# A change to a kernel

A Trainium2 kernel in raw Bass. Each change is traced through the code before it is run; then its result is given, and at the end why.

## The inputs

From the reference program:

~~~python
kernel_name = 'mk_adaln_d1_jaxref_r8_e7e124'
~~~

The reference program's inputs, by name, type and shape:

~~~text
L0_attn_hidden_states: float32 [8, 256, 128]
L0_attn_ln1_g: float32 [128]
L0_attn_ln1_b: float32 [128]
L0_attn_wq: float32 [128, 128]
L0_attn_bq: float32 [128]
L0_attn_wk: float32 [128, 128]
L0_attn_bk: float32 [128]
L0_attn_wv: float32 [128, 128]
L0_attn_bv: float32 [128]
L0_attn_wproj: float32 [128, 128]
L0_attn_bproj: float32 [128]
L0_attn_ln2_g: float32 [128]
L0_attn_ln2_b: float32 [128]
L0_attn_w1: float32 [128, 512]
L0_attn_b1: float32 [512]
L0_attn_w2: float32 [512, 128]
L0_attn_b2: float32 [128]
L0_ffn_Wg: float32 [8, 128, 128]
L0_ffn_Wu: float32 [8, 128, 128]
L0_ffn_Wd: float32 [8, 128, 128]
L0_ffn_Wr: float32 [128, 8]
L0_ffn_temperature: float32 [1]
L0_c: float32 [8, 128]
L0_wmod: float32 [128, 768]
~~~

## The kernel

This version passes the check below. Parts that the changes do not touch are left out, as marked.

~~~python
from contextlib import ExitStack
import concourse.bass as bass
from concourse import mybir
from concourse.alu_op_type import AluOpType as ALU
F32 = mybir.dt.float32
BF16 = mybir.dt.bfloat16
F32R = mybir.dt.float32r
ACT = mybir.ActivationFunctionType
AX_X = mybir.AxisListType.X
P = 128
B, S, D = 8, 256, 128
TPB = S // P
NT = B * TPB
NH, HD = 16, 8
H2 = NH // 2
WIN = 64
# ... lines 17 to 23 left out
FF = 4
E = 8
GT = 4
NG = NT // GT
GW = GT * P
LAG = 6
PIECES = 4
EPS = 1e-5
SCALE = float(HD) ** -0.5
CA, SA, GA, GB = range(4)
# ... lines 34 to 38 left out
def build(nc, x, wqkvp, w1, w2, wg, wu, wd, wr, temp, c_t, wmod, cols, rows, ident, alpha, vmask,
          earlier, out):
    ctx = ExitStack()
    def sb(name, shape, dt=F32):
        return ctx.enter_context(nc.sbuf_tensor(name, shape, dt))
    def sem(name):
        return ctx.enter_context(nc.semaphore(name))
# ... lines 46 to 49 left out
    def after(s, n):
        return (max(n, 0) if isinstance(n, int) else n) + ahead_by.get(s.name, 0)
    def apart(eng):
        eng.sem_inc(waits_met, 1)
    def ds(i, n):
        return slice(i, i + n) if isinstance(i, int) else bass.ds(i, n)
    with ctx:
        wa = sb("wa", [P, 4, D])
        w1s = sb("w1s", [P, FF, P])
        w2s = sb("w2s", [P, FF, D])
        wgs = sb("wgs", [P, E, P])
# ... lines 61 to 66 left out
        wms = sb("wms", [P, 6, D])
        col = sb("col", [P, 7 + FF])
        row = sb("row", [P, 2, D])
# ... lines 70 to 79 left out
        modb = sb("modb", [P, B, 4, D])
        modt = sb("modt", [P, 2, B])
        xs = sb("xs", [P, NT, D])
        res = sb("res", [P, NT, D])
        st = sb("st", [P, GT, 6])
        mv = sb("mv", [P, GT, 2])
        ve = sb("ve", [P, GT])
        rs = sb("rs", [P, GT])
        xh = sb("xh", [P, TPB, D])
        h1 = sb("h1", [P, TPB, D])
        x1h = sb("x1h", [P, TPB, D])
# ... lines 91 to 101 left out
        ctxn = sb("ctxn", [P, 2, 2, D])
        ctxt = sb("ctxt", [P, S])
        xh2 = [sb(f"xh2{i}", [P, GT, D]) for i in range(2)]
        h2t = sb("h2t", [P, NT * P])
        resb = sb("resb", [P, GT, D])
# ... lines 107 to 112 stand in the diff
        fin = sb("fin", [P, GT, D])
        with ExitStack() as attention:
            vb = [attention.enter_context(nc.sbuf_tensor(f"vb{i}", [P, 2, NH, 2, 2, VC], F32)) for i in range(2)]
# ... lines 116 to 119 left out
        gt = sb("gt", [P, FF, GW])
# ... lines 121 to 128 left out
        bk += [ctx.enter_context(nc.psum_tensor(f"bank{i}", [P, 512], F32)) for i in range(4, 8)]
        (psv, pst), (w0b, w1b) = bk[4:6], bk[6:8]
        scr = nc.dram_tensor("stack_scratch", [B, 2, TERMS, P, LINE], BF16, kind="Internal").ap()
# ... lines 132 to 138 stand in the diff
        warm_ready = sem("warm_ready")
        sc_step, sc_exp = sem("sc_step"), sem("sc_exp")
        scb_ready = sem("scb_ready")
        mod_done = sem("mod_done")
        mod_ready = sem("mod_ready")
# ... lines 144 to 160 left out
        pv_done = sem("pv_done")
        pvs_ready, pt_done = sem("pvs_ready"), sem("pt_done")
        norm_step = sem("norm_step")
# ... lines 164 to 170 stand in the diff
        w2_done = sem("w2_done")
        resb_ready = sem("resb_ready")
        comb_step = sem("comb_step")
        ln3_step, ln3_root = sem("ln3_step"), sem("ln3_root")
        t3_done, h3t_ready = sem("t3_done"), sem("h3t_ready")
        h3rest_ready = sem("h3rest_ready")
        wpart_ready, wrest_ready = sem("wpart_ready"), sem("wrest_ready")
# ... lines 178 to 185 left out
        ahead = [att_ready, ctxt_ready, proj_done, ctx_done, norm_step, exp_done, pv_done, pvs_ready, pt_done,
                 h2t_ready, t2_done]
        for s in ahead:
            counts_from(s, 1)
        counts_from(out_stored, 16)
        def finish(eng, g):
            eng.wait_ge(acc_step, after(acc_step, GT * E * (g + 1)))
            eng.wait_ge(out_stored, after(out_stored, 16 * g))
            gb = modb[:, ds(2 * g, 2), GB:GB + 1, :].broadcast_to([P, 2, TPB, D])
            eng.tensor_tensor(fin[:].rearrange("p (b k) d -> p b k d", b=2),
# ... lines 196 to 201 stand in the diff
        @block.sync
        def _(sp):
            def write_parts(b):
                sp.wait_ge(parts_step, after(parts_step, 3 * (b + 1)))
                parts = parts_of[b % 2]
                for t0, n, k, src in ((0, 3, 0, parts[:, 0:1, 0, :].broadcast_to([P, 3, LINE])),
                                      (3, 2, 0, parts[:, 1:2, 0, :].broadcast_to([P, 2, LINE])),
# ... lines 209 to 212 left out
                    dst = scr[b, k].rearrange("t p n -> p t n")
                    sp.dma_start(dst[:, t0:t0 + n, :], src).then_inc((q_written, k_written)[k][b % 2], 16)
            def read_stack(b, k, stack, written, ready):
                sp.wait_ge(written[b % 2], after(written[b % 2], 48 * (b // 2 + 1)))
                rows_of = scr[b, k].rearrange("t (d h) n -> (t d) h n", h=NH)
                for r in range(2):
                    sp.dma_start(stack[64 * r:64 * r + ROWS], rows_of[:, H2 * r:H2 * r + H2, :]).then_inc(ready, 16)
            def read_stacks(b):
                n = b % DEEP
                if b >= DEEP:
                    sp.wait_ge(b_done, after(b_done, 8 * (b - DEEP + 1)))
                read_stack(b, 0, qst[n][0], q_written, stack_ready[n])
                read_stack(b, 1, kst[n], k_written, stack_ready[n])
            def write_mrow(b, hf):
                sp.wait_ge(mt_ready, after(mt_ready, 2 * b + hf + 1))
                for par in range(2):
                    r, at = 64 * par + ROWS, 16 * par
                    sp.dma_start(qst[b % DEEP][hf][r:r + 2, :, 32 * hf:32 * hf + S],
# ... lines 231 to 233 left out
            sp.dma_start(xs[:, 0:TPB], x_v[:, 0:TPB]).then_inc(x_first, 16)
            sp.dma_start(cts[:], c_t).then_inc(c_loaded, 16)
            sp.dma_start(wms[:], wmod.rearrange("p (c d) -> p c d", c=6)).then_inc(c_loaded, 16)
            for dst, src in ((idf, ident), (col, cols),
                             (row, rows.rearrange("o (r d) -> o r d", r=2).broadcast_to([P, 2, D])),
                             (alph, alpha), (vmsk, vmask)):
                sp.dma_start(dst[:], src).then_inc(small_loaded, 16)
            sp.dma_start(xs[:, TPB:2 * TPB], x_v[:, TPB:2 * TPB]).then_inc(x_second, 16)
            sp.dma_start(wa[:], wqkvp.rearrange("p (c d) -> p c d", c=4)).then_inc(wa_loaded, 16)
            sp.dma_start(xs[:, 2 * TPB:NT], x_v[:, 2 * TPB:NT]).then_inc(x_rest, 16)
            sp.wait_ge(warm_ready, after(warm_ready, 1))
            for n in range(DEEP):
                for par in range(2):
                    r = 64 * par + ROWS
                    sp.dma_start(kst[n][r:r + 2], ones[0:2 * H2 * LINE // S]).then_inc(ones_ready, 16)
                for r, count in ((ROWS, 14), (ROWS + 14, 2)):
                    sp.dma_start(qst[n][0][r:r + count], ones[0:count * H2 * LINE // S]).then_inc(ones_ready, 16)
            sp.wait_ge(ones_ready, after(ones_ready, 16 * 4 * DEEP))
# ... lines 252 to 255 left out
            write_mrow(0, 0)
            write_mrow(0, 1)
# ... lines 258 to 270 stand in the diff
                if b + 1 < B:
                    write_mrow(b + 1, 0)
                if b + 3 < B:
# ... lines 274 to 281 stand in the diff
            with sp.Fori(0, NG) as g:
                sp.wait_ge(fin_step, after(fin_step, 2 * g + 2))
                apart(sp)
                sp.dma_start(out_v[:, ds(GT * g, GT)], fin[:]).then_inc(out_stored, 16)
            sp.wait_ge(out_stored, after(out_stored, 16 * NG))
        @block.tensor
        def _(pe):
# ... lines 289 to 315 left out
            def scores_a(b, pair):
                if pair == 0:
                    pe.wait_ge(stack_ready[b % DEEP], after(stack_ready[b % DEEP], 64 * (b // DEEP + 1)))
                elif pair == 2:
                    pe.wait_ge(odd_ready[b % DEEP], after(odd_ready[b % DEEP], 1 * (b // DEEP + 1)))
                pe.wait_ge(max_done, after(max_done, 4 * b + pair))
                eo, sel, n = pair // 2, pair % 2, b % DEEP
                for h2 in range(H2):
                    for half, at in spans(eo, sel):
                        for par in range(2):
                            rows_ = slice(64 * par, 64 * par + ROWS)
                            m = pe.matmul(psa[WIN * half:WIN * half + WIN, par, WIN * h2:WIN * h2 + WIN],
                                          qst[n][eo][rows_, h2, at:at + WIN], kst[n][rows_, h2, at:at + WIN],
                                          start=True, stop=True)
                            if h2 == H2 - 1 and half == 1:
                                m.then_inc(a_done, 1)
# ... lines 332 to 345 left out
            def transpose_m(b, hf):
                pe.wait_ge(mp_step, after(mp_step, 4 * b + 2 * hf + 2))
                pe.wait_ge(norm_step, after(norm_step, 3 * (2 * b + hf - 2)))
# ... lines 349 to 352 left out
            def probs_v(b, pair):
# ... lines 354 to 364 left out
                                          vb[n][:, eo, H2 * par + h2, sel, :, :], prob[:, par, h2, sel, :],
                                          start=True, stop=True)
                m.then_inc(pv_done, 1)
            def turn_sums(b, eo):
                pe.wait_ge(pvs_ready, after(pvs_ready, 2 * b + eo + 1))
                pe.wait_ge(mt_ready, after(mt_ready, min(2 * b + eo + 3, 2 * B)))
                for k in range(4):
                    m = pe.transpose(pst[:, k * P:(k + 1) * P], pvs[:, k, :], idf[:])
                m.then_inc(pt_done, 1)
            def gather_context(b):
                pe.wait_ge(norm_step, after(norm_step, 6 * (b + 1)))
                for eo in range(2):
                    for half in range(2):
                        at = 32 * eo + WIN * half
                        dst = w1b[:, at:at + 2 * P].rearrange("p (s q) -> p s q", s=2)[:, :, 0:WIN]
                        m = pe.matmul(dst, ctxn[:, eo, half, :], idf[:], start=(eo == half == 0), stop=True,
# ... lines 381 to 388 left out
            def turn_tokens(g):
                pe.wait_ge(xh2_ready, after(xh2_ready, g + 1))
# ... lines 391 to 394 left out
                for k in range(GT):
                    m = pe.transpose(bk[g % 2][:, k * P:(k + 1) * P], xh2[g % 2][:, k, :], idf[:])
                m.then_inc(t2_done, 1)
            def first(g, c):
                pe.wait_ge(h2t_ready, after(h2t_ready, g + 1))
                if g:
                    pe.wait_ge(gelu_done, after(gelu_done, FF * (g - 1) + c + 1))
                elif c < 2:
                    pe.wait_ge(exp_done, after(exp_done, 4 * B))
                elif c == 2:
                    pe.wait_ge(norm_step, after(norm_step, 6 * B))
                pe.matmul(bk[2 + c][:], w1s[:, c, :], h2t[:, GW * g:GW * (g + 1)], start=True, stop=True
                          ).then_inc(w1_done, 1)
            for s in ahead:
# ... lines 409 to 429 left out
            pe.wait_ge(mod_ready, after(mod_ready, 4))
# ... lines 431 to 434 left out
            pe.wait_ge(mod_ready, after(mod_ready, 10))
# ... lines 436 to 445 left out
            pe.wait_ge(mod_ready, after(mod_ready, 2 * B))
            scores_a(0, 0)
            project_qk(2)
            scores_a(0, 1)
            keep_busy(6)
            transpose_m(0, 0)
            scores_a(0, 2)
            scores_a(0, 3)
# ... lines 454 to 456 left out
            def half_step(b, eo):
                ahead, prep, later = b + 1 < B, b + 3 < B, b + 4 < B
# ... lines 459 to 464 left out
                if ahead:
                    scores_a(b + 1, 2 * eo)
                if b or eo:
                    turn_sums(b - 1 + eo, 1 - eo)
                if eo == 0:
                    if b and prep:
                        pe.wait_ge(att_ready, after(att_ready, b - 1))
                        project_qk(b + 3)
                    if not ahead:
                        turn_tokens(0)
                elif ahead:
# ... lines 476 to 478 left out
                    project_v(b + 1, 1)
                else:
# ... lines 481 to 490 stand in the diff
                    else:
                        if prep:
                            pe.wait_ge(qk_ready, after(qk_ready, 4 * (b + 4)))
                        gather_context(b - 1)
                else:
# ... lines 496 to 500 left out
                    if not ahead:
                        turn_tokens(2)
                probs_v(b, 2 * eo + 1)
                if ahead:
                    transpose_m(b + 1, eo)
# ... lines 506 to 512 stand in the diff
            pe.wait_ge(att_ready, after(att_ready, B - 1))
            gather_context(B - 1)
            first(0, 2)
            project_out(B - 1)
            def second(g, c):
                if c == 0 and g:
                    pe.wait_ge(comb_step, after(comb_step, 3 * g - 2))
                pe.wait_ge(gelu_done, after(gelu_done, FF * g + c + 1))
                for k in range(GT):
                    m = pe.matmul(bk[6][:, k * P:(k + 1) * P], gt[:, c, k * P:(k + 1) * P], w2s[:, c, :],
                                  start=(c == 0 and k == 0), stop=(c == FF - 1), skip_group_check=True)
                m.then_inc(w2_done, 1)
            def turn_normed(g, bank):
                pe.wait_ge(ln3_step, after(ln3_step, 13 * (g + 1)))
                if g < 2:
                    pe.wait_ge(h2t_ready, after(h2t_ready, NG))
                for k in range(GT):
                    m = pe.transpose(bank[:, k * P:(k + 1) * P], xh2[g % 2][:, k, :], idf[:])
# ... lines 531 to 536 stand in the diff
                m.then_inc(router_done, 1)
            def by_parts(bank, w, g, e):
                tokens, tokens_rest = h3part[:, ds(GW * g, GW)], h3rest[:, ds(GW * g, GW)]
# ... lines 540 to 550 left out
            def down(u, e):
                pe.wait_ge(hh_ready, after(hh_ready, u + 1))
                pe.wait_ge(acc_step, after(acc_step, GT * (u - 1)))
                for k in range(GT):
# ... lines 555 to 558 left out
            for g in range(NG):
                for c in range(FF):
                    if g < NG - 1:
                        first(g + 1, c)
                    second(g, c)
                    if c == 2 and g == NG - 1:
                        router(1)
                if g == 0:
                    turn_tokens(NG - 1)
                elif g < NG - 1:
# ... lines 569 to 576 stand in the diff
                if u == 1:
                    turn_normed(NG - 2, bk[4])
                elif u == 3:
                    router(NG - 2)
                elif u == E + 3:
                    turn_normed(NG - 1, bk[6])
                elif u == E + 5:
                    router(NG - 1)
        @block.scalar
        def _(act):
            def copy_mod(b, bank):
                act.wait_ge(mod_done, after(mod_done, b + 1))
                act.activation(modb[:, ds(b, 1), CA, :], bank[:, 0:D], ACT.Identity, bias=1.0).then_inc(mod_ready, 1)
                act.activation(modb[:, ds(b, 1), SA:, :], bank[:, D:4 * D], ACT.Copy).then_inc(mod_ready, 1)
# ... lines 591 to 617 left out
            def copy_v(b):
# ... lines 619 to 621 left out
                for eo in range(2):
                    for half in range(2):
                        p = slice(WIN * half, WIN * half + WIN)
                        src = w0b[p, 2 * P * eo:2 * P * (eo + 1)].rearrange("p (s h d) -> p s h d", s=2, d=HD)
                        dst = vb[n][p, eo, :, :, half, 0:HD].rearrange("p h s d -> p s h d")
                        act.activation(dst, src, ACT.Copy).then_inc(v_ready, 1)
# ... lines 628 to 668 left out
            def step(b):
                ahead, prep, later = b + 1 < B, b + 3 < B, b + 4 < B
# ... lines 671 to 675 left out
                if not ahead:
# ... lines 677 to 684 left out
                if ahead:
# ... lines 686 to 691 left out
                if not ahead:
# ... lines 693 to 696 left out
            def copy_h3t(g, bank):
                act.wait_ge(t3_done, after(t3_done, g + 1))
                for j in range(2):
                    b = 2 * g + j
                    for dst in (h3t[:, S * b:S * (b + 1)], h3part[:, S * b:S * (b + 1)]):
# ... lines 702 to 708 stand in the diff
                act.wait_ge(gate_done, after(gate_done, u + 1))
                act.wait_ge(hh_ready, after(hh_ready, u - 1))
                act.activation(sg[e % 2][:], bk[e % 2][:], ACT.Silu).then_inc(silu_done, 1)
            for g in range(NG):
                for c in range(FF):
                    if g == 0 and c == 2:
                        copy_ctxt(B - 1)
                    act.wait_ge(w1_done, after(w1_done, FF * g + c + 1))
                    act.wait_ge(w2_done, after(w2_done, FF * (g - 1) + c + 1))
# ... lines 718 to 724 stand in the diff
                    if g == 3 and c == 3:
                        copy_h3t(1, bk[1])
                    if g == 1 and c == 1:
                        copy_h2t(NG - 1)
                if g == 2:
                    copy_h3t(0, bk[0])
            def routing_exps(part, j):
                tiles = slice(*ROUTED[part])
                act.wait_ge(rt_step, after(rt_step, RT_ALL * part + (RT_DIST if j else 1)))
                for dst, factor in ((2, -1.0 / 0.1), (3, -1.0 / 0.3)) if j else ((1, -1.0),):
                    act.activation(rt[dst][:, tiles], rt[0][:, tiles], ACT.Exp, scale=factor).then_inc(rt_exp, 1)
            routing_exps(0, 0)
            routing_exps(0, 1)
            for e in range(E):
                silu(e, e)
                if e == 1:
                    copy_h3t(NG - 2, bk[4])
            for e in range(E):
                silu(E + e, e)
                if e == 4:
                    copy_h3t(NG - 1, bk[6])
# ... lines 746 to 749 left out
            with act.Fori(2, NG) as g:
# ... lines 751 to 753 left out
        def _(pool):
            def root(dst, src, n, s):
                pool.tensor_tensor(dst, src, mhalf[:, 0:n], ALU.pow).then_inc(s, 1)
            def two(ap):
                return ap.rearrange("p (o d) -> p o d", o=1).broadcast_to([P, TPB, D])
# ... lines 759 to 761 left out
            def norm_x(b):
# ... lines 763 to 765 left out
                else:
                    pool.wait_ge(ln_dve, after(ln_dve, 14 * b + 7))
                    pool.wait_ge(mod_ready, after(mod_ready, 2 * (b + 1)))
# ... lines 769 to 771 left out
                    pool.tensor_tensor(h1[:], h1[:], modb[:, ds(b, 1), SA, :].broadcast_to([P, TPB, D]), ALU.add
                                       ).then_inc(ln_pool, 1)
                    pool.wait_ge(ln_pool, after(ln_pool, 5 * b + 3))
                pool.tensor_tensor(res[:, ds(TPB * b, TPB), :], h1[:], two(row[:, 0, :]), ALU.add
# ... lines 776 to 779 left out
            def root_tokens(g):
                pool.wait_ge(ln2_step, after(ln2_step, 9 * (g + 1)))
                root(rs[:, 0:GT], ve[:, 0:GT], GT, ln2_root)
# ... lines 783 to 787 left out
            def cut_m(b, hf):
                pool.wait_ge(max_done, after(max_done, 4 * b + 2 * hf + 2))
                pool.wait_ge(mt_done, after(mt_done, 2 * b + hf))
                src = nm[:, 4 * hf:4 * hf + 4, :].rearrange("p (a s) h -> p s a h", a=2)
                high, low = mp[:, :, :, 0], mp[:, :, :, 1]
                pool.tensor_copy(high, src).then_inc(mp_step, 1)
                pool.wait_ge(mp_step, after(mp_step, 4 * b + 2 * hf + 1))
                pool.tensor_tensor(low, src, high, ALU.subtract).then_inc(mp_step, 1)
# ... lines 796 to 809 left out
            first_root_x(2)
            norm_x(2)
# ... lines 812 to 821 stand in the diff
                    copy_x1v(b + 2)
                if b == 0:
                    first_root_x(4)
                if b + 1 < B:
                    cut_m(b + 1, 0)
# ... lines 827 to 829 left out
                    second_root_x(b + 4)
                if group is not None:
# ... lines 832 to 837 stand in the diff
            for b in range(B):
                step(b)
            def token_rest(g):
                pool.wait_ge(h3t_ready, after(h3t_ready, 4 * (g + 1)))
                tokens = slice(GW * g, GW * (g + 1))
# ... lines 843 to 877 stand in the diff
        def _(dve):
            def stats(src_of, s, base, n, st_, mv_, ve_):
# ... lines 880 to 885 left out
                dve.tensor_scalar(ve_, mv_[:, 0:n, 1], EPS, None, ALU.add).then_inc(s, 1)
            def standard(dst, src, mean, r):
                return dve.tensor_scalar(dst, src, mean, r, ALU.subtract, ALU.mult)
            def ln_a(b):
                stats(lambda k: xs[:, ds(TPB * b + k, 1), :], ln_dve, 14 * b, TPB, st, mv, ve[:, 0:TPB])
            def ln_b(b):
                dve.wait_ge(ln_pool, after(ln_pool, 5 * b + 1))
                for k in range(TPB):
                    standard(xh[:, k, :], xs[:, ds(TPB * b + k, 1), :], mv[:, k, 0:1], rs[:, k:k + 1]
                             ).then_inc(ln_dve, 1)
            def norm_early(b):
                dve.wait_ge(ln_dve, after(ln_dve, 14 * b + 7))
                dve.wait_ge(mod_ready, after(mod_ready, 2 * (b + 1)))
                dve.wait_ge(ln_pool, after(ln_pool, 5 * b - 1))
                dve.tensor_tensor(h1[:], xh[:], modb[:, b:b + 1, CA, :].broadcast_to([P, TPB, D]), ALU.mult
                                  ).then_inc(early_norm, 1)
                dve.wait_ge(early_norm, after(early_norm, 2 * b + 1))
                dve.tensor_tensor(h1[:], h1[:], modb[:, b:b + 1, SA, :].broadcast_to([P, TPB, D]), ALU.add
                                  ).then_inc(early_norm, 1)
            def ln_c(b):
                if b < EARLY:
                    dve.wait_ge(early_norm, after(early_norm, 2 * (b + 1)))
                else:
                    dve.wait_ge(ln_dve, after(ln_dve, 14 * b + 7))
                    dve.wait_ge(ln_pool, after(ln_pool, 5 * b + 3))
                stats(lambda k: h1[:, k, :], ln_dve, 14 * b + 7, TPB, st, mv, ve[:, 0:TPB])
            def ln_d(b):
                dve.wait_ge(ln_pool, after(ln_pool, 5 * b + 5))
                dve.wait_ge(xt_done, after(xt_done, b))
                for k in range(TPB):
                    standard(x1h[:, k, :], h1[:, k, :], mv[:, k, 0:1], rs[:, k:k + 1]).then_inc(ln_dve, 1)
# ... lines 917 to 920 left out
            def cut_qk(b, half):
                parts = parts_of[b % 2]
                if half == 0:
                    dve.wait_ge(qk_ready, after(qk_ready, 4 * (b + 1)))
                    dve.tensor_tensor(qkr[:], qk[:], parts[:, 0], ALU.subtract).then_inc(parts_step, 1)
                else:
                    dve.wait_ge(parts_step, after(parts_step, 3 * b + 1))
                    dve.tensor_copy(parts[:, 1], qkr[:]).then_inc(parts_step, 1)
                    dve.wait_ge(parts_step, after(parts_step, 3 * b + 2))
                    dve.tensor_tensor(parts[:, 2], qkr[:], parts[:, 1], ALU.subtract).then_inc(parts_step, 1)
            def maxima(b, pair):
                dve.wait_ge(a_done, after(a_done, 8 * b + 2 * pair + 2))
                eo, sel = pair // 2, pair % 2
                dve.wait_ge(mp_step, after(mp_step, 4 * (b - 1) + 2 * eo + 2))
                groups = nm[:, 4 * eo:4 * eo + 4, :].rearrange("p (a s) h -> p a s h", a=2)[:, :, sel, :]
                dve.tensor_reduce(groups, psa[:].rearrange("p a (h k) -> p a h k", h=H2), AX_X, ALU.max,
                                  negate=True).then_inc(max_done, 1)
            def copy_odd(b):
                n = b % DEEP
                dve.wait_ge(stack_ready[n], after(stack_ready[n], 64 * (b // DEEP + 1)))
                dve.tensor_copy(qst[n][1][0:64 + ROWS], qst[n][0][0:64 + ROWS]).then_inc(odd_ready[n], 1)
            def copy_mt(b, hf):
                dve.wait_ge(mt_done, after(mt_done, 2 * b + hf + 1))
                dve.wait_ge(mrow_ready[hf], after(mrow_ready[hf], 32 * b))
                dve.tensor_copy(mt[hf][:], pst[0:32, 0:128].bitcast(BF16)).then_inc(mt_ready, 1)
            def normalise(b, eo):
                dve.wait_ge(pt_done, after(pt_done, 2 * b + eo + 1))
                base = 6 * b + 3 * eo
                sums = pst[:].rearrange("p (h f v) -> p h f v", h=NH, v=VC)
                dve.wait_ge(norm_step, after(norm_step, base))
                dve.reciprocal(rsum[:], sums[:, :, :, HD]).then_inc(norm_step, 1)
                dve.wait_ge(norm_step, after(norm_step, base + 1))
                dve.tensor_tensor(fac[:], rsum[:], alph[:, eo:eo + 1, :].broadcast_to([P, NH, 2]), ALU.mult
                                  ).then_inc(norm_step, 1)
                dve.wait_ge(norm_step, after(norm_step, base + 2))
                dve.wait_ge(ctx_done, after(ctx_done, b))
                dst = ctxn[:, eo, :, :].rearrange("p f (h d) -> p h f d", d=HD)
                f = fac[:].rearrange("p h (f o) -> p h f o", o=1)
                dve.tensor_tensor(dst, sums[:, :, :, 0:HD], f.broadcast_to([P, NH, 2, HD]), ALU.mult
                                  ).then_inc(norm_step, 1)
            def attention_out(b):
                dve.wait_ge(proj_done, after(proj_done, b + 1))
                dve.wait_ge(ln_pool, after(ln_pool, 5 * b + 4))
                tiles = res[:, ds(TPB * b, TPB), :]
                dve.tensor_tensor(tiles, w1b[:, 0:S].rearrange("p (k d) -> p k d", k=TPB), tiles, ALU.add
                                  ).then_inc(att_ready, 1)
            def ln2_stats(g):
                dve.wait_ge(att_ready, after(att_ready, 2 * (g + 1)))
                stats(lambda k: res[:, GT * g + k, :], ln2_step, 9 * g, GT, st, mv, ve[:, 0:GT])
            def normed_tokens(g):
                dve.wait_ge(ln2_root, after(ln2_root, g + 1))
                dve.wait_ge(t2_done, after(t2_done, g - 1))
                for k in range(GT):
# ... lines 974 to 992 stand in the diff
            dve.reciprocal(sce[:, 2, :], sce[:, 1, :]).then_inc(sc_step, 1)
            dve.wait_ge(sc_step, after(sc_step, 2))
            dve.tensor_tensor(sce[:, 3, :], sce[:, 2, :], cts[:], ALU.mult).then_inc(sc_step, 1)
# ... lines 996 to 998 left out
            ln_a(0)
            spread_sc(2, B - 2)
            dve.wait_ge(consts_pool, after(consts_pool, 1))
            ln_b(0)
            norm_early(0)
            ln_c(0)
            dve.wait_ge(small_loaded, after(small_loaded, 80))
            dve.tensor_copy(idb[:], idf[:]).then_inc(consts, 1)
            dve.tensor_scalar(bqs[:], col[:, BQ:BQ + 1], SCALE, None, ALU.mult).then_inc(consts, 1)
            ln_d(0)
            dve.wait_ge(x_second, after(x_second, 16))
            ln_a(1)
            ln_b(1)
            norm_early(1)
            ln_c(1)
            cut_qk(0, 0)
            cut_qk(0, 1)
            ln_d(1)
            dve.wait_ge(x_rest, after(x_rest, 16))
            ln_a(2)
            dve.wait_ge(consts_pool, after(consts_pool, 5))
            for n in range(2):
                for half in range(2):
                    p = slice(WIN * half, WIN * half + WIN)
                    for sel in range(2):
                        dve.tensor_copy(vb[n][p, :, :, sel, half, HD],
                                        vmsk[p, :, sel:sel + 1].broadcast_to([WIN, 2, NH])).then_inc(consts, 1)
            ln_b(2)
            norm_early(2)
            ln_c(2)
            cut_qk(1, 0)
            cut_qk(1, 1)
            ln_d(2)
            ln_a(3)
            maxima(0, 0)
            ln_b(3)
            maxima(0, 1)
            norm_early(3)
            copy_odd(0)
            copy_mt(0, 0)
            maxima(0, 2)
            ln_c(3)
            maxima(0, 3)
# ... lines 1042 to 1064 stand in the diff
                if group is not None:
# ... lines 1066 to 1100 stand in the diff
            normed_tokens(NG - 1)
            def combine(g):
                dve.wait_ge(w2_done, after(w2_done, FF * (g + 1)))
                dve.wait_ge(resb_ready, after(resb_ready, g + 1))
                tiles = xs[:, GT * g:GT * (g + 1), :]
                dve.tensor_tensor(comb[:], bk[6][:].rearrange("p (k d) -> p k d", k=GT), resb[:], ALU.add
                                  ).then_inc(comb_step, 1)
                dve.wait_ge(comb_step, after(comb_step, 3 * g + 1))
                ga = modb[:, 2 * g:2 * g + 2, GA:GA + 1, :].broadcast_to([P, 2, TPB, D])
                comb_v = comb[:].rearrange("p (b k) d -> p b k d", b=2)
                dve.tensor_tensor(comb_v, comb_v, ga, ALU.mult).then_inc(comb_step, 1)
                dve.wait_ge(comb_step, after(comb_step, 3 * g + 2))
                dve.tensor_tensor(tiles, tiles, comb[:], ALU.add).then_inc(comb_step, 1)
                dve.wait_ge(comb_step, after(comb_step, 3 * g + 3))
            def ln3_stats(g):
                stats(lambda k: xs[:, GT * g + k, :], ln3_step, 13 * g, GT, st, mv, ve[:, 0:GT])
            def ln3_out(g, beside=range(0)):
                dve.wait_ge(ln3_root, after(ln3_root, g + 1))
                if g < 2:
                    dve.wait_ge(t2_done, after(t2_done, NG))
                else:
                    dve.wait_ge(t3_done, after(t3_done, g - 1))
                for k in range(GT):
                    standard(xh2[g % 2][:, k, :], xs[:, GT * g + k, :], mv[:, k, 0:1], rs[:, k:k + 1]
                             ).then_inc(ln3_step, 1)
                    for step in beside[len(beside) * k // GT:len(beside) * (k + 1) // GT]:
                        route(0, step)
            def product(u, e):
# ... lines 1129 to 1131 left out
                dve.tensor_tensor(hh[e][:], sg[e % 2][:], bk[2 + e % 2][:], ALU.mult).then_inc(hh_ready, 1)
            def per_token(t, shape):
                return t.rearrange("p (t o) -> p t o", o=1).broadcast_to(shape)
            def route(part, step):
# ... lines 1136 to 1138 left out
                larger, equal = [t[:, t0:t1] for t in rc]
# ... lines 1140 to 1142 left out
                if step == 1:
                    dve.wait_ge(router_done, after(router_done, -(-t1 // GT)))
# ... lines 1145 to 1180 left out
                elif step == 15:
                    m = dve.tensor_reduce(sum_1, fb, AX_X, ALU.add)
# ... lines 1183 to 1186 left out
                elif step == 18:
                    m = dve.tensor_tensor(fb, fb, per_token(sum_2, by_e), ALU.mult)
                elif step == 19:
                    m = dve.tensor_scalar(sum_1, sum_z, 1e-8, None, ALU.is_lt)
                elif step == 20:
                    m = dve.tensor_scalar(sum_2, sum_z, 1e-8, None, ALU.is_ge)
                elif step == 21:
                    m = dve.tensor_tensor(fb, fb, per_token(sum_1, by_e), ALU.mult)
                elif step == 22:
                    m = dve.tensor_tensor(wz, wz, per_token(sum_2, by_e), ALU.mult)
                elif step == 23:
                    m = dve.tensor_tensor(wz, wz, fb, ALU.add)
                elif step == 24:
                    m = dve.tensor_reduce(sum_z, wz, AX_X, ALU.add)
# ... lines 1201 to 1204 left out
                elif step == RT_ALL:
                    m = dve.tensor_tensor(wz, wz, per_token(sum_1, by_e), ALU.mult)
                m.then_inc(rt_step, 1)
            def accumulate(g, e, beside=range(0)):
# ... lines 1209 to 1212 left out
                dve.wait_ge(acc_step, after(acc_step, GT * u))
                for k in range(GT):
                    src, w = bk[4 + e % 2][:, k * P:(k + 1) * P], rt[2][:, ds(GT * g + k, 1), e]
                    if e == 0:
                        dve.tensor_scalar(acc[:, k, :], src, w, None, ALU.mult).then_inc(acc_step, 1)
                    else:
                        dve.scalar_tensor_tensor(out=acc[:, k, :], in0=src, scalar=w, in1=acc[:, k, :], op0=ALU.mult,
# ... lines 1220 to 1234 stand in the diff
            ln3_out(NG - 2, range(2, RT_DIST + 1))
            for e, last in enumerate(FIRST_ROUTING):
                for step in range(FIRST_ROUTING[e - 1] + 1 if e else RT_DIST + 1, last + 1):
# ... lines 1238 to 1242 left out
            for e in range(LAG, E):
                accumulate(0, e - LAG)
                if e == LAG:
                    combine(NG - 1)
            for u in range(E, E * NG):
                if u == E + 1:
                    ln3_stats(NG - 1)
                elif u == E + 2:
                    ln3_out(NG - 1)
                elif u == 2 * E + LAG:
                    dve.wait_ge(rt_step, after(rt_step, 2 * RT_ALL))
# ... lines 1254 to 1259 stand in the diff
    if u < first:
        return range(u - LAG, u - LAG + 1) if u >= LAG else range(0)
    done = [first - LAG + n for n in CATCH_UP]
# ... lines 1263 to 1270 left out
def kernel(**inputs):
# ... lines 1272 to 1280 left out
        for eo in range(2):
# ... lines 1282 to 1289 left out
    by_dim = np.arange(D).reshape(NH, HD).T.reshape(D)
    wmod = a["wmod"].reshape(D, 6, D)[:, [1, 0, 2, 5, 3, 4], :].reshape(D, 6 * D)
    arrays = {
        "x": a["hidden_states"].reshape(NT, P, D).transpose(1, 0, 2).reshape(P, NT * D),
        "wqkvp": np.concatenate([a["wq"][:, by_dim], a["wk"][:, by_dim], a["wv"], a["wproj"]], axis=1),
        "w1": a["w1"], "w2": a["w2"].reshape(FF, P, D).transpose(1, 0, 2).reshape(P, FF * D),
        "wg": a["Wg"].transpose(1, 0, 2).reshape(P, E * P), "wu": a["Wu"].transpose(1, 0, 2).reshape(P, E * P),
        "wd": a["Wd"].transpose(1, 0, 2).reshape(P, E * D), "wr": a["Wr"],
# ... lines 1298 to 1314 left out
~~~

## The check

Each version is built for the chip and then run in the instruction-level simulator with its race detector on. The run must end, and the outputs must be finite and agree with the reference within bounds. A version can fail by a data race, a semaphore race, a deadlock, NaN or inf, wrong values, a read of memory that it has not written, or a refusal by the build. The simulator fills memory that was never written with NaN and refuses most reads of bytes that still belong to an earlier tile.

## Change 1, to the kernel above

~~~diff
--- before.py
+++ after.py
@@ -107,6 +107,7 @@
         comb = sb("comb", [P, GT, D])
         rt = [sb(f"rt{i}", [P, NT, E]) for i in range(5)]
         rc = [sb(f"rc{i}", [P, NT, E, E]) for i in range(2)]
+        gsize = sb("gsize", [P, B, D])
         rsm = [sb(f"rsm{i}", [P, NT]) for i in range(3)]
         sg = [sb(f"sg{i}", [P, GW]) for i in range(2)]
         acc = sb("acc", [P, GT, D])
@@ -132,7 +133,7 @@
         waits_met = sem("waits_met")
         x_first, x_second, x_rest = sem("x_first"), sem("x_second"), sem("x_rest")
         c_loaded, small_loaded, wa_loaded = sem("c_loaded"), sem("small_loaded"), sem("wa_loaded")
-        late_loaded = sem("late_loaded")
+        late_loaded, moe_loaded = sem("late_loaded"), sem("moe_loaded")
         consts = sem("consts")
         consts_pool = sem("consts_pool")
         ones_ready = sem("ones_ready")
@@ -164,7 +165,7 @@
         ctx_done, ctxt_ready = sem("ctx_done"), sem("ctxt_ready")
         proj_done, att_ready = sem("proj_done"), sem("att_ready")
         ln2_step, ln2_root = sem("ln2_step"), sem("ln2_root")
-        gate_step = sem("gate_step")
+        gate_a_step, gate_b_step = sem("gate_a_step"), sem("gate_b_step")
         xh2_ready = sem("xh2_ready")
         t2_done, h2t_ready = sem("t2_done"), sem("h2t_ready")
         w1_done, gelu_done = sem("w1_done"), sem("gelu_done")
@@ -196,6 +197,15 @@
                               acc[:].rearrange("p (b k) d -> p b k d", b=2), gb, ALU.mult).then_inc(fin_step, 1)
             eng.wait_ge(fin_step, after(fin_step, 2 * g + 1))
             eng.tensor_tensor(fin[:], fin[:], xs[:, ds(GT * g, GT), :], ALU.add).then_inc(fin_step, 1)
+        def gate(eng, c, size, step):
+            eng.wait_ge(mod_ready, after(mod_ready, 2 * B))
+            g_v = modb[:, :, c, :]
+            eng.tensor_scalar(size, g_v, 0.25, 2.0, ALU.abs_max, ALU.mult).then_inc(step, 1)
+            eng.wait_ge(step, after(step, 1))
+            eng.tensor_scalar(g_v, g_v, 0.0, 0.5, ALU.is_ge, ALU.subtract).then_inc(step, 1)
+            eng.wait_ge(step, after(step, 2))
+            eng.tensor_tensor(g_v, g_v, size, ALU.mult).then_inc(step, 1)
+            eng.wait_ge(step, after(step, 3))
         block = ctx.enter_context(nc.Block())
         def group_normed(b):
             return b - (B - NG + 1) if b >= B - NG + 1 else None
@@ -258,13 +268,15 @@
             write_parts(2)
             def load_late():
                 for dst, src in ((w1s, w1.rearrange("p (c d) -> p c d", c=FF)),
-                                 (w2s, w2.rearrange("p (c d) -> p c d", c=FF)),
-                                 (wgs, wg.rearrange("p (e i) -> p e i", e=E)),
+                                 (w2s, w2.rearrange("p (c d) -> p c d", c=FF))):
+                    sp.dma_start(dst[:], src).then_inc(late_loaded, 16)
+            def load_moe():
+                for dst, src in ((wgs, wg.rearrange("p (e i) -> p e i", e=E)),
                                  (wus, wu.rearrange("p (e i) -> p e i", e=E)),
                                  (wds, wd.rearrange("p (e d) -> p e d", e=E)), (wrs, wr),
                                  (temps, temp.rearrange("(o n) -> o n", o=1).broadcast_to([P, 1])),
                                  (earl, earlier.rearrange("o e f -> o e f").broadcast_to([P, E, E]))):
-                    sp.dma_start(dst[:], src).then_inc(late_loaded, 16)
+                    sp.dma_start(dst[:], src).then_inc(moe_loaded, 16)
             def step(b):
                 if b + 2 < B:
                     read_stacks(b + 2)
@@ -274,8 +286,10 @@
                     write_parts(b + 3)
                 if b + 1 < B:
                     write_mrow(b + 1, 1)
-                if b == B - 2:
+                if b == B - 3:
                     load_late()
+                elif b == B - 2:
+                    load_moe()
             for b in range(B):
                 step(b)
             out_v = out.rearrange("b (k p) d -> p (b k) d", p=P)
@@ -481,10 +495,12 @@
                     turn_tokens(1)
                 if not later:
                     keep_busy(2)
-                if ahead:
+                if ahead and (b or eo):
                     scores_a(b + 1, 2 * eo + 1)
                 probs_v(b, 2 * eo)
                 scores_b(b, 2 * eo + 1)
+                if b == eo == 0:
+                    scores_a(1, 1)
                 if eo == 0:
                     if b == 0:
                         project_qk(3)
@@ -506,7 +522,7 @@
             for b in range(B):
                 for eo in range(2):
                     half_step(b, eo)
-            pe.wait_ge(late_loaded, after(late_loaded, 128))
+            pe.wait_ge(late_loaded, after(late_loaded, 32))
             first(0, 0)
             turn_sums(B - 1, 1)
             first(0, 1)
@@ -531,6 +547,8 @@
                 m.then_inc(t3_done, 1)
             def router(g):
                 pe.wait_ge(h3t_ready, after(h3t_ready, 4 * (g + 1)))
+                if g == 0:
+                    pe.wait_ge(moe_loaded, after(moe_loaded, 96))
                 for k in range(GT):
                     t = GT * g + k
                     m = pe.matmul(bk[7][:, E * t:E * t + E], h3t[:, t * P:(t + 1) * P], wrs[:], start=True, stop=True)
@@ -569,8 +587,9 @@
                     turn_normed(g - 1, bk[g - 1])
                 if g == 2:
                     router(0)
-            pe.wait_ge(wrest_ready, after(wrest_ready, PIECES))
             for u in range(E * NG):
+                if u in (0, E // 2):
+                    pe.wait_ge(wrest_ready, after(wrest_ready, PIECES // 2 if u == 0 else PIECES))
                 gate_up(u // E, u % E)
                 for v in downs_after(u):
                     down(v, v % E)
@@ -702,7 +721,7 @@
                         act.activation(dst, bank[:, S * j:S * (j + 1)], ACT.Identity, bias=modt[:, 0, b:b + 1],
                                        scale=modt[:, 1, b:b + 1]).then_inc(h3t_ready, 1)
             def weight_part(i):
-                w, e = i // 2, E // 2 * (i % 2)
+                w, e = i % 2, E // 2 * (i // 2)
                 act.activation(wpart[:, w, e:e + E // 2, :], (wgs, wus)[w][:, e:e + E // 2, :],
                                ACT.Copy).then_inc(wpart_ready, 1)
             def silu(u, e):
@@ -718,7 +737,7 @@
                     act.activation(gt[:, c, :], bk[2 + c][:], ACT.Gelu, bias=col[:, B1 + c:B1 + c + 1]
                                    ).then_inc(gelu_done, 1)
                     if g == 0 and c == 3:
-                        act.wait_ge(late_loaded, after(late_loaded, 128))
+                        act.wait_ge(moe_loaded, after(moe_loaded, 96))
                         weight_part(0)
                     if g == 1 and c > 0:
                         weight_part(c)
@@ -812,10 +831,16 @@
             second_root_x(2)
             copy_x1v(1)
             first_root_x(3)
+            cut_m(0, 0)
             norm_x(3)
-            cut_m(0, 0)
             second_root_x(3)
             cut_m(0, 1)
+            def bias_residual(g):
+                if g == 0:
+                    pool.wait_ge(att_ready, after(att_ready, 2))
+                pool.wait_ge(comb_step, after(comb_step, 3 * g - 2))
+                pool.tensor_tensor(resb[:], res[:, GT * g:GT * (g + 1), :],
+                                   row[:, 1:2, :].broadcast_to([P, GT, D]), ALU.add).then_inc(resb_ready, 1)
             def step(b):
                 group = group_normed(b)
                 if b + 2 < B:
@@ -832,6 +857,8 @@
                     root_tokens(group)
                 if b + 1 < B:
                     cut_m(b + 1, 1)
+                else:
+                    bias_residual(0)
                 if b + 5 < B:
                     first_root_x(b + 5)
                     norm_x(b + 5)
@@ -843,35 +870,37 @@
                 pool.tensor_tensor(h3rest[:, tokens], h3t[:, tokens], h3part[:, tokens].bitcast(F32), ALU.subtract
                                    ).then_inc(h3rest_ready, 1)
             def weight_rest(i):
-                w, e = i // 2, E // 2 * (i % 2)
+                w, e = i % 2, E // 2 * (i // 2)
                 pool.wait_ge(wpart_ready, after(wpart_ready, i + 1))
                 pool.tensor_tensor(wrest[:, w, e:e + E // 2, :], (wgs, wus)[w][:, e:e + E // 2, :],
                                    wpart[:, w, e:e + E // 2, :].bitcast(F32), ALU.subtract).then_inc(wrest_ready, 1)
-            def bias_residual(g):
-                pool.wait_ge(comb_step, after(comb_step, 3 * g - 2))
-                pool.tensor_tensor(resb[:], res[:, GT * g:GT * (g + 1), :],
-                                   row[:, 1:2, :].broadcast_to([P, GT, D]), ALU.add).then_inc(resb_ready, 1)
-            root_tokens(NG - 1)
-            bias_residual(0)
-            weight_rest(0)
             def root_normed(g):
                 pool.wait_ge(ln3_step, after(ln3_step, 13 * g + 9))
                 root(rs[:, 0:GT], ve[:, 0:GT], GT, ln3_root)
+            def normed(g):
+                pool.wait_ge(ln3_step, after(ln3_step, 13 * (g + 1)))
+            root_tokens(NG - 1)
+            pool.wait_ge(xh2_ready, after(xh2_ready, NG))
+            weight_rest(0)
+            bias_residual(1)
             root_normed(0)
-            bias_residual(1)
+            normed(0)
             weight_rest(1)
+            bias_residual(2)
+            root_normed(1)
+            normed(1)
             weight_rest(2)
-            root_normed(1)
-            bias_residual(2)
+            bias_residual(3)
+            root_normed(2)
+            normed(2)
+            token_rest(0)
             weight_rest(3)
-            token_rest(0)
-            root_normed(2)
-            bias_residual(3)
             token_rest(1)
             root_normed(3)
+            normed(3)
             token_rest(2)
             token_rest(3)
-            pool.wait_ge(gate_step, after(gate_step, 8))
+            gate(pool, GB, gsize[:], gate_b_step)
             with pool.Fori(0, NG - 1) as g:
                 finish(pool, g)
         @block.vector
@@ -974,19 +1003,6 @@
                     t = GT * g + k
                     m = standard(xh2[g % 2][:, k, :], res[:, t, :], mv[:, k, 0:1], rs[:, k:k + 1])
                 m.then_inc(xh2_ready, 1)
-            def gate(c):
-                dve.wait_ge(mod_ready, after(mod_ready, 2 * B))
-                g_v, step_ = modb[:, :, c, :], 4 * (c - GA)
-                size = rc[0][:].rearrange("p t e f -> p (t e f)").rearrange("p (b d) -> p b d", b=B)
-                dve.scalar_tensor_tensor(out=size, in0=g_v, scalar=-1.0, in1=g_v, op0=ALU.mult, op1=ALU.max
-                                         ).then_inc(gate_step, 1)
-                dve.wait_ge(gate_step, after(gate_step, step_ + 1))
-                dve.tensor_scalar(size, size, 0.25, None, ALU.max).then_inc(gate_step, 1)
-                dve.tensor_scalar(g_v, g_v, 0.0, 2.0, ALU.is_ge, ALU.mult).then_inc(gate_step, 1)
-                dve.wait_ge(gate_step, after(gate_step, step_ + 3))
-                dve.scalar_tensor_tensor(out=g_v, in0=g_v, scalar=1.0, in1=size, op0=ALU.subtract, op1=ALU.mult
-                                         ).then_inc(gate_step, 1)
-                dve.wait_ge(gate_step, after(gate_step, step_ + 4))
             dve.wait_ge(sc_exp, after(sc_exp, 1))
             dve.tensor_scalar(sce[:, 1, :], sce[:, 0, :], 1.0, None, ALU.add).then_inc(sc_step, 1)
             dve.wait_ge(sc_step, after(sc_step, 1))
@@ -1042,23 +1058,36 @@
             ln_d(3)
             cut_qk(2, 0)
             copy_mt(0, 1)
-            cut_qk(2, 1)
+            def first_step():
+                maxima(1, 0)
+                cut_qk(2, 1)
+                ln_a(4)
+                maxima(1, 1)
+                copy_odd(1)
+                ln_b(4)
+                norm_early(4)
+                ln_c(4)
+                copy_mt(1, 0)
+                cut_qk(3, 0)
+                maxima(1, 2)
+                ln_d(4)
+                normalise(0, 0)
+                maxima(1, 3)
+                cut_qk(3, 1)
+                copy_mt(1, 1)
+                ln_a(5)
             def step(b):
                 ahead, prep, group = b + 1 < B, b + 3 < B, group_normed(b)
                 if ahead:
                     maxima(b + 1, 0)
-                if b:
-                    normalise(b - 1, 1)
-                else:
-                    ln_a(4)
+                if b == 1:
+                    ln_b(5)
+                normalise(b - 1, 1)
                 if ahead:
                     maxima(b + 1, 1)
                 if ahead:
                     copy_odd(b + 1)
-                if b == 0:
-                    ln_b(4)
-                    norm_early(4)
-                elif b + 4 < B:
+                if b + 4 < B:
                     ln_c(b + 4)
                 if prep:
                     cut_qk(b + 3, 0)
@@ -1066,35 +1095,30 @@
                     ln2_stats(group)
                 if ahead:
                     copy_mt(b + 1, 0)
-                if b and b + 4 < B:
+                if b + 4 < B:
                     ln_d(b + 4)
                 if ahead:
                     maxima(b + 1, 2)
+                else:
+                    normed_tokens(group)
                 normalise(b, 0)
-                if b == 0:
-                    ln_c(4)
                 if ahead:
                     maxima(b + 1, 3)
-                if b == 0:
-                    ln_d(4)
-                elif b + 5 < B:
+                if b + 5 < B:
                     ln_a(b + 5)
                 if prep:
                     cut_qk(b + 3, 1)
-                if b:
-                    attention_out(b - 1)
-                if group is not None:
+                attention_out(b - 1)
+                if group is not None and ahead:
                     normed_tokens(group)
                 if ahead:
                     copy_mt(b + 1, 1)
-                else:
-                    gate(GA)
-                if b == 0:
-                    ln_a(5)
                 if b + 5 < B:
                     ln_b(b + 5)
-            for b in range(B):
+            first_step()
+            for b in range(1, B):
                 step(b)
+            gate(dve, GA, rc[0][:].rearrange("p t e f -> p (t e f)").rearrange("p (b d) -> p b d", b=B), gate_a_step)
             normalise(B - 1, 1)
             attention_out(B - 1)
             ln2_stats(NG - 1)
@@ -1220,15 +1244,13 @@
                                                  op1=ALU.add).then_inc(acc_step, 1)
                     for step in beside[len(beside) * k // GT:len(beside) * (k + 1) // GT]:
                         route(1, step)
-            dve.wait_ge(late_loaded, after(late_loaded, 128))
+            dve.wait_ge(moe_loaded, after(moe_loaded, 96))
             dve.reciprocal(rtemp[:], temps[:]).then_inc(consts, 1)
             dve.wait_ge(consts, after(consts, 11))
             for g in range(NG - 2):
                 combine(g)
                 ln3_stats(g)
                 ln3_out(g)
-                if g == 0:
-                    gate(GB)
             combine(NG - 2)
             ln3_stats(NG - 2)
             route(0, 1)
@@ -1254,6 +1276,7 @@
                 product(u, u % E)
                 for v in downs_after(u):
                     accumulate(v // E, v % E, SECOND_ROUTING.get(u, range(0)))
+            dve.wait_ge(gate_b_step, after(gate_b_step, 3))
             finish(dve, NG - 1)
 def downs_after(u):
     first = E * (NG - 1)
~~~

### Trace

1. The diff, in order.
- SBUF: `gsize` [P, B, D] F32, 4 KiB per partition.
- Semaphores: `moe_loaded`; `gate_step` splits into `gate_a_step` and `gate_b_step`.
- `gate(eng, c, size, step)` becomes shared: three ops on a `modb` plane.
- Sync: w1s/w2s load at b=5 on `late_loaded`, six MoE loads at b=6 on `moe_loaded`.
- PE: `scores_a(1, 1)` moves later in half step (0,0); waits become 32 and 96; `wrest_ready` is awaited at u=0 and u=4.
- ACT: new piece index for `weight_part`, wait on `moe_loaded`.
- Pool: `cut_m(0,0)` earlier, `bias_residual(0)` in the last step, a new tail order, gate GB at the end.
- DVE: old step 0 becomes `first_step`; in step 7 `normed_tokens(2)` moves before `normalise(7, 0)`; gate GA follows the steps; gate GB leaves; `finish` waits on `gate_b_step`.

2. Do the load counts add up? `late_loaded`: two DMAs, 32, and PE waits 32 before `first(0, 0)`. `moe_loaded`: wgs, wus, wds, wrs, temps, earl, 6 × 16 = 96. ACT waits 96 before `weight_part(0)`, DVE before reading `temps`, PE in `router(0)` at g=2, before `router(1)` and every `down`. Pool reads wgs/wus only after `wpart_ready`, which ACT increments after its own wait. Each wait is for the full count, the only value that the Trainium skill's DMA page accepts as landed.

3. Do the pieces match their consumers? i=0,1,2,3 gives (w,e) = (0,0),(1,0),(0,4),(1,4). Count 2 covers both matrices for experts 0..3, used by u=0..3; u=4 waits for 4. ACT and Pool use the same mapping. Closed.

4. Gate arithmetic: size = 2·max(|g|, 0.25); the sign term is +0.5 or -0.5; the product is ±max(|g|, 0.25), as before. Waits for 1, 2 and 3 separate the dependent ops. GA is read by `combine` on DVE after count 3. GB is read by Pool's `finish` after its own count 3 and by DVE's `finish` after `gate_b_step` 3. Both gates wait `mod_ready` 16. `gsize` is written by the first op before it is read. All operands are SBUF, so Pool touches no PSUM. The Trainium skill does not say whether Pool takes `abs_max`.

5. Pool's tail: can it lock? `weight_rest(0)` needs ACT at g=0,c=3. `bias_residual(1)` needs comb_step 1, from `combine(0)`, which needs resb_ready 1, given in Pool's last step. `normed(0)` needs ln3_step 13, after ln3_root 1, just produced, and t2_done 4, from PE after g=0. `bias_residual(2)` needs 4 and `bias_residual(3)` needs 7, from combines whose `resb` was already produced. `normed(2)` needs 39; `ln3_out(2)` carries route steps that need ACT's exponentials and `router(1)`, with h3t_ready 8 from ACT at g=3,c=3. None of those printed waits needs Pool's later `token_rest(0)`. `root_normed(3)` needs ln3_step 48, from DVE at u=9, and groups 0 and 1 of `h3rest` precede it. No cycle.

6. `bias_residual(0)` reads `res` tiles 0..3, batches 0 and 1; att_ready 2 covers both. `bias_residual(1)` through `(3)` follow `root_tokens(3)`, whose ln2_step wait follows att_ready 8. Closed.

7. `first_step`: `copy_mt(1,0)` needs mt_done 3, so mp_step 6, so max_done 6, given by `maxima(1,1)` earlier. `copy_mt(1,1)` needs `transpose_m(1,1)`, which waits norm_step 3, given by `normalise(0,0)` earlier. `ln_d(4)` waits ln_pool 25 before `ln_a(5)` rewrites `ve`. `ln_b(5)` waits ln_pool 26, from Pool's step 0 after `cut_m(1,1)`, whose max_done 8 has been given. The moved `scores_a(1,1)` still waits max_done 5.

8. Last DVE step, b=7, group 2. The old order was `normalise(7,0)`, `attention_out(6)`, `normed_tokens(2)`. The new order is `normed_tokens(2)`, `normalise(7,0)`, `attention_out(6)`. For progress: ln2_root 3 follows `ln2_stats(2)`, and t2_done 1 comes from `turn_tokens(0)` in half step (7,0). No lock there. The semaphore xh2_ready=3 now rises before `normalise(7,0)` instead of after it.

9. Did that increment carry another ordering? `normalise(7,0)` reads `pst` (bk[5]) in its reciprocal and its final multiply, the latter reaching norm_step 45. PE's `turn_sums(7,1)` overwrites all four 128-column pieces of `pst`. Its own waits are pvs_ready 16 and `mt_ready` with min(2·7+1+3, 16) = 16. `mt_ready` 16 is `copy_mt(7,1)`, in DVE step 6, before `normalise(7,0)`. In middle trips the guard works: `turn_sums(3,1)` waits mt_ready 10, whose `transpose_m(4,1)` waited norm_step 3·7 = 21, thus `normalise(3,0)`. At b=7 there is no `transpose_m(8, 1)`, and the clamp hides that.

10. Does another printed PE wait reach norm_step 45 before `turn_sums(7,1)`? `gather_context(6)` waits 42, which protects `turn_sums(7,0)` only. `late_loaded` 32 comes from DMA. `first(0,0)` waits h2t_ready 1 and exp_done 32. `att_ready` B-1 = 7 and `gather_context(7)` (norm_step 48) stand after `turn_sums(7,1)`. `first(0,2)`, with its norm_step 48, is later too. In the old version `turn_tokens(2)` in half step (7,1) waited xh2_ready 3, which DVE raised after waiting ctx_done and issuing `normalise(7,0)` and `attention_out(6)`. The first waited norm_step 44 before its last multiply, and in-order DVE completion put that multiply before the increment. Now xh2_ready 3 says nothing of those reads.

11. Could ACT supply it through pvs_ready 16? That means `pvs` of (7,1) copied from `psv`; its natural needs are pv_done and pt_done 15, and pt_done 15 is PE's own `turn_sums(7,0)`, not DVE's consumption. ACT lines 677 to 696, PE lines 391 to 394 and 496 to 500 are left out, so an extra wait there cannot be excluded. On the printed lines the PE write to bk[5] and DVE's reads of it are unordered. The Trainium skill's PSUM page makes simultaneous TensorE write and VectorE read of one bank × quadrant a collision, besides the overwritten sums.

12. `gsize` adds 4 KiB; the SBUF total cannot be formed from the printed lines. Weighing: loads, weight pieces, gates and Pool's tail close. The reordered `normed_tokens(2)` removes the only printed edge from `normalise(7,0)` to `turn_sums(7,1)`. The race detector is expected to report `pst`, unless a hidden wait closes it.

Verdict before the run: it fails with a data race (chance of passing: 36 in 100).

### Result

The version was refused by the build.

~~~text
AssertionError: tensor_scalar on nc.gpsimd: op0=abs_max and op1=mult must each be one of bypass, add, subtract, mult, max, min, is_equal, is_gt, is_ge, is_le, is_lt, the Pool engine's TENSOR_SCALAR op set (neuron-cc: NCC_IXCG966 "Instruction engine check failed (Pool)"; a bit-vector op pair is a Vector-engine-only form there, NCC_IBIR766). not_equal and the bit-vector ops run on nc.vector.tensor_scalar; divide, pow, mod and abs_max on neither engine's tensor_scalar
  line 1336, in kernel: build(nc, *args)
  line 772, in build: @block.gpsimd
  line 903, in _: gate(pool, GB, gsize[:], gate_b_step)
  line 203, in gate: eng.tensor_scalar(size, g_v, 0.25, 2.0, ALU.abs_max, ALU.mult).then_inc(step, 1)
~~~

## Trying a fix

The refusal comes while the kernel is built. Line 903 calls `gate` for GB on Pool, and line 203 gives `tensor_scalar` the pair `abs_max`, `mult`; `mult` is in the printed set, `abs_max` is not. The change set this off by replacing the old `mult`/`max` absolute value. The message rules `abs_max` out on `nc.vector.tensor_scalar` too, so the GA call through `dve` has the same fault, and moving GB would not help. A repair must form max(|g|, 0.25) with its sign from listed ops in the shared helper. With s = (g >= 0) - 0.5, g·s is |g|/2; max 0.125, times 4 gives 2·max(|g|, 0.25); times s restores the sign. Four dependent ops need counts 1 to 4, and DVE's wait for GB must become 4.

~~~diff
--- before.py
+++ after.py
@@ -201,10 +201,12 @@
             eng.wait_ge(mod_ready, after(mod_ready, 2 * B))
             g_v = modb[:, :, c, :]
-            eng.tensor_scalar(size, g_v, 0.25, 2.0, ALU.abs_max, ALU.mult).then_inc(step, 1)
+            eng.tensor_scalar(size, g_v, 0.0, 0.5, ALU.is_ge, ALU.subtract).then_inc(step, 1)
             eng.wait_ge(step, after(step, 1))
-            eng.tensor_scalar(g_v, g_v, 0.0, 0.5, ALU.is_ge, ALU.subtract).then_inc(step, 1)
+            eng.tensor_tensor(g_v, g_v, size, ALU.mult).then_inc(step, 1)
             eng.wait_ge(step, after(step, 2))
+            eng.tensor_scalar(g_v, g_v, 0.125, 4.0, ALU.max, ALU.mult).then_inc(step, 1)
+            eng.wait_ge(step, after(step, 3))
             eng.tensor_tensor(g_v, g_v, size, ALU.mult).then_inc(step, 1)
-            eng.wait_ge(step, after(step, 3))
+            eng.wait_ge(step, after(step, 4))
         block = ctx.enter_context(nc.Block())
         def group_normed(b):
@@ -1277,5 +1279,5 @@
                 for v in downs_after(u):
                     accumulate(v // E, v % E, SECOND_ROUTING.get(u, range(0)))
-            dve.wait_ge(gate_b_step, after(gate_b_step, 3))
+            dve.wait_ge(gate_b_step, after(gate_b_step, 4))
             finish(dve, NG - 1)
 def downs_after(u):
~~~

Both gate calls now use only listed ops. The factors are powers of two, so the values stay those of the old gate for ordinary inputs, zero included. The four counts separate every dependent pair, and the last also guards DVE's `finish`. No space is added. The first fault may hide another: steps 9 and 10 find no printed order between `normalise(7, 0)` and `turn_sums(7, 1)` on `pst`. A left-out wait may supply it, which leaves the outcome near even. Chance of passing: 54 in 100.

The patched version failed with a data race.

~~~text
PsumBankConflict: PSUM bank conflict (core 0): PE WRITE(bank5) and the earlier DVE READ(bank5) both use PSUM bank 5, partitions 0-31, and nothing orders them: the earlier instruction is DVE instruction #307 and engine PE is only synchronized with DVE instructions through #304. Two engines may not access one 2048-byte PSUM bank within the same 32-partition quadrant at the same time, reads included and whether or not their bytes overlap (here partitions 0-127 on DVE and 0-127 on PE): the bank is one single-ported RAM per partition and the hardware does not arbitrate. On trn2 the NEFF runs to completion and NRT reports TRAINIUM_NC_ERROR_TYPE_PSUM_COLLISION (NRT_EXEC_COMPLETED_WITH_ERR, code 1004), a colliding read can return corrupted data and a colliding Activation or DVE write is mostly dropped; measured for every pairing of a PE write, an Activation read or write and a DVE read or write in one block, clean across quadrants and across banks. Order the two with a semaphore wait, or put them on different banks. (neuron-cc's scheduler fences such pairs, in a pass concourse does not run; 
~~~

### A second try, on top of the first

The first try cured the refusal; the race of steps 9 and 10, hidden behind it, now shows. Bank 5 is `pst`. The text is cut at its end and names no source line, but the numbers fit: if only instructions without waits are counted, the four writes of `normed_tokens(2)` end at #304, where `xh2_ready` 3 is raised, and `normalise(7, 0)` is #305 to #307, its last multiply reading `pst`. `turn_sums(7, 1)` is likely the PE write. The change moved `normed_tokens(group)` ahead of `normalise(b, 0)`, so `xh2_ready` 3 no longer covers that read. The repair must give PE `norm_step` 6B-3 = 45. A wait before `turn_sums(B - 1, 1)` supplies it and keeps the new DVE order; `turn_sums(7, 0)` already follows the 42 in `gather_context(6)`, and `first(0, 3)` follows the 48.

~~~diff
--- before.py
+++ after.py
@@ -527,4 +527,5 @@
             pe.wait_ge(late_loaded, after(late_loaded, 32))
             first(0, 0)
+            pe.wait_ge(norm_step, after(norm_step, 6 * B - 3))
             turn_sums(B - 1, 1)
             first(0, 1)
~~~

Count 45 is raised by the last multiply of `normalise(7, 0)`, after its reciprocal, so both reads of bank 5 end before PE writes. No lock is seen: that multiply needs pt_done 15 and ctx_done 7, both from PE work queued earlier, and `normed_tokens(2)` needs t2_done 1 and ln2_root 3. The waits for 42 before and 48 after keep the order. The remaining risk is a later fault that this race hid, perhaps in the new tail or SBUF reuse. Chance of passing: 83 in 100.

The patched version passed the check.

The pass confirms that the refusal and the bank 5 conflict are gone; the patched version was not run on a chip. The two tries together cure both faults: the first the refusal, the second the conflict. The wait adds only the order that the conflict needed, and gives up nothing of the change but that PE cannot start `turn_sums(7, 1)` and what follows before `normalise(7, 0)` ends. The same wait could stand inside `turn_sums`, with 3 * (2 * b + eo). That the first conflict's instructions were those of `normalise` and `turn_sums` rests on a count and on steps 9 and 10. The call of `first(0, 3)` is not printed, so that it follows the wait for 48 is inferred.

## Why change 1 failed

The deciding rule comes from the build's message: each op of a Pool `tensor_scalar` must be in that engine's short set, and `abs_max` is on neither engine's. Before the change the Vector gate formed the magnitude with `scalar_tensor_tensor`, mult by -1.0 and then max, so the op never appeared.

The second fault rests on the rule of the Trainium skill's PSUM page that a TensorE write and a VectorE read of one bank and quadrant must not meet. A semaphore wait that reaches the last read orders them. In earlier trips the unclamped `mt_ready` count carried that order through `transpose_m`. In the last trip the old DVE order carried it through the `xh2_ready` increment, which came after `normalise(7, 0)`.

On a chip. The build refuses this version, so no program exists and nothing reaches a chip.

The trace in hindsight. Step 4 went wrong. It checked the arithmetic and the waits, left open whether Pool takes `abs_max`, and moved on, so an open legality question was treated as harmless. The diff replaced a two-input `scalar_tensor_tensor` with an ALU op found nowhere else in the printed kernel, and handed it to a second engine. That was the ground for ranking a build refusal first, since the build comes before any race. Step 12 repeated the error by counting the gates among the parts that close, and its verdict named a data race where the build refused the version.

The race was real all the same. Once the build accepted the gate, the simulator reported the bank 5 conflict that steps 8 to 11 had traced, and the wait for `norm_step` 45 removed it. The deciding steps 9 and 10 hold. The verdict failed only in what the check would meet first.

To carry over. When a change brings in an ALU op that the printed kernel uses nowhere else, or moves elementwise code to Pool, check each op of each `tensor_scalar` against that engine's op set before weighing any race, because a build refusal comes first. Then still mend the race that the trace found, because the refusal only hides it.
